# A change to a kernel

A Trainium2 kernel in Tile. Each change is traced through the code before it is run; then its result is given, and at the end why.

## The inputs

From the reference program:

~~~python
kernel_name = 'mk_adj_resnorm_d4_adj_64_d46c98'
~~~

The reference program's inputs, by name, type and shape:

~~~text
x: float32 [3327, 64]
adj: float32 [3327, 3327]
L0_gnn_W: float32 [64, 128]
L1_gnn_weight: float32 [64, 64]
L1_gnn_bias: float32 [64]
L2_gnn_W: float32 [128, 64]
L2_gnn_b: float32 [64]
L3_gnn_weight: float32 [64, 64]
L3_gnn_bias: float32 [64]
~~~

## The kernel

This version passes the check below. Parts that the changes do not touch are left out, as marked.

~~~python
from contextlib import ExitStack
import concourse.bass as bass
import concourse.tile as tile
from concourse import mybir
from concourse._compat import with_exitstack
from concourse.masks import make_identity
FP = mybir.dt.float32
BF = mybir.dt.bfloat16
FR = mybir.dt.float32r
I32 = mybir.dt.int32
U16 = mybir.dt.uint16
U8 = mybir.dt.uint8
AF = mybir.ActivationFunctionType
ALU = mybir.AluOpType
AX = mybir.AxisListType
PSUM = bass.MemoryType.PSUM
N = 3327
P = 128
NB = 26
NP = NB * P
D = 64
CH = 832
HC = CH // 2
NCH = NP // CH
ORDER = (0, 3, 1, 2)
GROUPS = {0: (0, 6), 3: (20, 26), 1: (6, 13), 2: (13, 20)}
ORDER2 = (2, 3, 1, 0)
GROUPS2 = {2: (13, 19), 3: (19, 26), 1: (7, 13), 0: (0, 7)}
GB = 7
PAIRS = [0, 1, 2, 3, 4, 5, 10, 11, 12, 6, 7, 8, 9]
EARLY = 9
LN_EPS = 1e-5
MIN_NORM = 1e-15
MAP_MIN = 1e-15
TANH_CLIP = 1.0 - 1e-5
N0 = 0.25
C1, C2, C3 = 0.666678, 0.39892487, 0.31451103
LN_SHIFT = 40
RSQRT_MAGIC = 1597463007.0
S_FAR = 60.0
F3 = -0.40563387
FD = -1.39663527
FB = 0.04357218
FG = 1.76325574
NEAR_SS = S_FAR * LN_EPS / (1.0 - S_FAR / D) if S_FAR < D else 1e30
MAX_NEIGH = 100
LN2 = 0.6931471805599453
LATE_RANKS = 3
LATE_LAG = 2
L0_SPILL = 6
L0_LAG = 3
L1_ENGINES = "GVGGGV"
L1_AHEAD = 6
L1_LAST = 4
L1_GROUP = 2
OWN1_AT = 3
EPILOGUE1_AT = 7
OWN2_AT = 10
LATE_AT = 3
ORDER3 = (2, 1, 0, 3)
EARLY3 = (7, 8, 9, 10, 11, 12, 4, 5, 6)
LATE3 = (0, 1, 2, 3)
AHEAD3 = (4, 5)
L3_AMONG = {2: (3, 5, 7, 9, 11, 12), 3: (1, 2, 3, 4, 5, 6, 7, 8, 9, 10, 11)}
L3_ENGINES = "SGSGSSGSGSSGSGSGSG" + "SGSGSG" + "SSSSSSSSSSSS" + "SG" * 8
L3_FIRST = 2
M16 = 9
BITS_AHEAD = 2
BITS_AHEAD_WIDE = 6
@with_exitstack
def four_gnn_layers_kernel(
    ctx: ExitStack,
    tc: tile.TileContext,
    x: bass.AP,
    xt: bass.AP,
    adjt: bass.AP,
    w0t: bass.AP,
    w1: bass.AP,
    b1: bass.AP,
    w2: bass.AP,
    b2: bass.AP,
    w3: bass.AP,
    b3: bass.AP,
    out: bass.AP,
):
    nc = tc.nc
    const = ctx.enter_context(tc.tile_pool(name="const", bufs=1))
    nodes = ctx.enter_context(tc.tile_pool(name="nodes", bufs=1))
    small = ctx.enter_context(tc.tile_pool(name="small", bufs=2))
    adjp = ctx.enter_context(tc.tile_pool(name="adjp", bufs=4))
    yp = ctx.enter_context(tc.tile_pool(name="yp", bufs=2))
    w0 = const.tile([D, 2, D], FP, name="w0")
    nc.scalar.dma_start(out=w0, in_=w0t.rearrange("(t k) f -> k t f", t=2))
    ident = const.tile([P, P], FP, name="ident")
    make_identity(nc, ident)
    basis = const.tile([D, D], FP, name="basis")
    nc.gpsimd.memset(basis, -1.0 / 56)
    nc.gpsimd.affine_select(
        out=basis, in_=basis, compare_op=ALU.not_equal, fill=55.0 / 56, base=0,
        pattern=[[-1, D]], channel_multiplier=1,
    )
    nc.gpsimd.memset(basis[0:1, :], 0.125)
    nc.gpsimd.memset(basis[:, 0:1], 0.125)
    def issue_after(ins, other):
        tc.add_manual_dep(
            ins.ins, other.ins.name,
            mybir.DependencyInfo(mybir.DependencyClass.NoSync, mybir.DependencyReason.DATA),
            reason="order",
        )
    def turn(t, dst, behind=None):
        m = const.tile([P, 2], FP, name="turn_m", bufs=2)[0 : t.shape[0], :]
        issued = nc.vector.tensor_reduce(m[:, 0:1], t, axis=AX.X, op=ALU.add)
        if behind is not None:
            issue_after(issued, behind)
        nc.vector.scalar_tensor_tensor(
            m[:, 1:2], m[:, 0:1], -0.125, t[:, 0:1], op0=ALU.mult, op1=ALU.add
        )
        nc.vector.tensor_scalar(m[:, 1:2], m[:, 1:2], 1.0 / 7, None, op0=ALU.mult)
        nc.vector.tensor_scalar(dst[:, 1:D], t[:, 1:D], m[:, 1:2], None, op0=ALU.add)
        return nc.vector.tensor_scalar(dst[:, 0:1], m[:, 0:1], 0.125, None, op0=ALU.mult)
    nc.vector.tensor_add(w0[:, 0, :], w0[:, 0, :], ident[0:D, 0:D])
    w0r = const.tile([D, 2, D], FP, name="w0r")
    for k in range(2):
        turned = turn(w0[:, k, :], w0r[:, k, :])
    w1s = const.tile([D, D], FP, name="w1s")
    w2s = const.tile([D, 2, D], FP, name="w2s")
    w3s = const.tile([P, D], FP, name="w3s")
    b2s = const.tile([1, D], FP, name="b2s")
    bias = {name: const.tile([P, 1, D], FP, name=f"bias_{name}") for name in ("b1", "b3")}
    def load_weights():
        nc.sync.dma_start(out=w1s, in_=w1)
        nc.sync.dma_start(out=w2s, in_=w2.rearrange("(t k) f -> k t f", t=2))
        for h in range(2):
            nc.sync.dma_start(out=w3s[h * D : (h + 1) * D, :], in_=w3)
        nc.sync.dma_start(out=b2s, in_=b2.partition_broadcast(1))
        nc.sync.dma_start(out=bias["b1"][:, 0, :], in_=b1.partition_broadcast(P))
        nc.sync.dma_start(out=bias["b3"][:, 0, :], in_=b3.partition_broadcast(P))
    sign = const.tile([P, 1], FP, name="sign")
    nc.gpsimd.memset(sign, 1.0)
    nc.gpsimd.memset(sign[0:1, :], -1.0)
    nc.gpsimd.memset(sign[D : D + 1, :], -1.0)
    exp_bias = const.tile([P, 1], FP, name="exp_bias")
    nc.gpsimd.memset(exp_bias, 0.5 * LN_SHIFT * 0.6931471805599453)
    ln_eps = const.tile([P, 1], FP, name="ln_eps")
    nc.gpsimd.memset(ln_eps, LN_EPS)
    far_bias = const.tile([P, 1], FP, name="far_bias")
    nc.gpsimd.memset(far_bias, FB - 0.5)
    tri = const.tile([P, P], BF, name="tri")
    nc.gpsimd.memset(tri, -1.0)
    nc.gpsimd.affine_select(
        out=tri, in_=tri, compare_op=ALU.is_gt, fill=0.0, base=0,
        pattern=[[-1, P]], channel_multiplier=1,
    )
    nc.gpsimd.affine_select(
        out=tri, in_=tri, compare_op=ALU.not_equal, fill=float(MAX_NEIGH), base=0,
        pattern=[[-1, P]], channel_multiplier=1,
    )
    nc.gpsimd.memset(tri[:, P - 1 : P], -1.0)
    minus = const.tile([P, P], BF, name="minus")
    nc.gpsimd.memset(minus, -1.0)
    minus_last = const.tile([P, 1], FP, name="minus_last")
    last_bias = const.tile([P, 1], FP, name="last_bias")
    for t, value in ((minus_last, -1.0), (last_bias, 200.0)):
        nc.gpsimd.memset(t, 0.0)
        nc.gpsimd.affine_select(
            out=t, in_=t, compare_op=ALU.not_equal, fill=value, base=1 - P,
            pattern=[[0, 1]], channel_multiplier=1,
        )
    nothing = const.tile([P, 1], FP, name="nothing")
    deg = const.tile([P, NB], FP, name="deg")
    ones = const.tile([P, 1], FP, name="ones")
    nc.gpsimd.memset(ones, 1.0)
    real = const.tile([P, NB], FP, name="real")
    nc.gpsimd.memset(real, 1.0)
    nc.gpsimd.affine_select(
        out=real, in_=real, compare_op=ALU.is_ge, fill=0.0, base=N - 1,
        pattern=[[-P, NB]], channel_multiplier=-1,
    )
    near = const.tile([P, NB], FP, name="near_nodes")
    n_near = const.tile([1, 1], I32, name="n_near")
    om = const.tile([P, NB], FP, name="om")
    scale1 = const.tile([P, NB], FP, name="scale1")
    scale2 = const.tile([P, NB], FP, name="scale2")
    w1r = const.tile([D, D], FP, name="w1r")
    wl1 = const.tile([P, D + 2], FP, name="wl1")
    wl2 = const.tile([P, 2 * D], FP, name="wl2")
    nc.gpsimd.memset(wl1, 0.0)
    nc.gpsimd.memset(wl2, 0.0)
    rank = nodes.tile([P, NCH - 1, NB, CH], U8, name="rank")
    xr = nodes.tile([P, NB, D], FP, name="xr")
    nc.gpsimd.memset(xr[:, :, 0:1], 0.0)
    sums = nodes.tile([P, NP], FP, name="sums")
    xu = nodes.tile([P, NB, D + 2], FP, name="xu")
    uw = nodes.tile([P, 2, NP], FP, name="uw")
    ut, wt = uw[:, 0, :], uw[:, 1, :]
    twice = nodes.tile([P, GB, 2, D], FP, name="twice")
    last_a = nodes.tile([P, CH], FP, name="last_a")
    last_more = nodes.tile([P, CH], U8, name="last_more")
    y_last = nodes.tile([P, GB, D], FP, name="y_last")
    ss_last = nodes.tile([P, GB], FP, name="ss_last")
    x3 = xu[:, :, 0:D]
    last_rank = uw.rearrange("p t n -> p (t n)").bitcast(U8)[:, 0 : NB * CH]
    last_rank = last_rank.rearrange("p (b i) -> p b i", b=NB)
    def load_adj(c, jp, t=None):
        if isinstance(t, list):
            for k in range(2):
                nc.sync.dma_start(out=t[k], in_=adjt[c, 2 * jp + k])
            return t
        if t is None:
            t = adjp.tile([P, 2, CH], FP, name="adj", tag="adj")
        nc.sync.dma_start(out=t, in_=adjt[c, 2 * jp : 2 * jp + 2].rearrange("b p i -> p b i"))
        return t
    class Banks:
        def __init__(self, stack, name):
            self.pool = stack.enter_context(tc.tile_pool(name=name, bufs=1, space=PSUM))
            self.turns = [0, 1, 2]
        def pair(self, which=None):
            if which is None:
                which = self.turns.pop(0)
                self.turns.append(which)
            return self.pool.tile([P, 2, 512], FP, name=f"two{which}", tag=f"two{which}")
        def short(self):
            which = self.turns.pop(0)
            self.turns.insert(1, which)
            return self.pair(which)
        def one(self, which):
            return self.pool.tile([P, 512], FP, name=f"one{which}", tag=f"one{which}")
    def per_block(t, nb, width):
        if len(t.shape) == 3:
            t = t.rearrange("p t c -> p (t c)")
        return t[:, 0 : nb * width].rearrange("p (b f) -> p b f", f=width)
    def col(t, nb, width=D):
        return t[:, 0:nb].unsqueeze(2).to_broadcast([P, nb, width])
    def blocks_of(c, groups=GROUPS):
        return (*groups[c], groups[c][1] - groups[c][0])
    class Work:
        def __init__(self, nb, bank=None):
            self.nb, self.bank, self.tiles = nb, bank, {}
        def __call__(self, name):
            in_psum = ("root", "ss", "s", "a")
            if self.bank is None or name not in in_psum:
                if name not in self.tiles:
                    self.tiles[name] = small.tile([P, GB], FP, name=name, tag=name)
                return self.tiles[name][:, 0 : self.nb]
            k = GB * (D + in_psum.index(name))
            return self.bank[:, k : k + self.nb]
# ... lines 247 to 274 left out
    def all_of(steps):
        while True:
            try:
                next(steps)
            except StopIteration as end:
                return end.value
    def step(steps, behind):
        issued = next(steps, None)
        if issued is None:
            return False
        if behind is not None:
            for ins in issued if isinstance(issued, list) else [issued]:
                issue_after(ins, behind)
        return True
    def sum_of_squares(y, nb, s, alone=False, sq=None, made=None):
        width = y.shape[2]
        if sq is None:
            sq = small.tile([P, GB, D], FP, name="sq", tag="sq", bufs=1)
        if alone:
            nc.vector.tensor_mul(sq[:, 0:nb, 0:width], y, y)
        else:
            squares = nc.scalar.activation(sq[:, 0:nb, 0:width], y, AF.Square)
            if made is not None:
                made.append(squares)
        return nc.vector.tensor_reduce(s, sq[:, 0:nb, 0:width], axis=AX.X, op=ALU.add)
    def variance(s, work):
        v = work("var")
        return v, nc.vector.tensor_scalar(v, s, 1.0 / D, LN_EPS, op0=ALU.mult, op1=ALU.add)
    def deviation(s, work):
        return rsqrt(variance(s, work)[0], work)
    def table_root(s, work, behind=None):
        y, h = work("root"), work("part")
        issued = nc.scalar.activation(y, s, AF.Abs_reciprocal_sqrt, bias=ln_eps, scale=1.0 / D)
        if behind is not None:
            issue_after(issued, behind)
        nc.vector.scalar_tensor_tensor(h, s, D * LN_EPS, y, op0=ALU.add, op1=ALU.mult)
        nc.vector.tensor_mul(h, h, y)
        nc.vector.scalar_tensor_tensor(y, h, -3.0 * D, y, op0=ALU.add, op1=ALU.mult)
        return y
    def table_norm(s, work):
        y, h = work("root"), work("part")
        nc.scalar.activation(y, s, AF.Abs_reciprocal_sqrt)
        nc.vector.tensor_mul(h, s, y)
        nc.vector.tensor_mul(h, h, y)
        nc.vector.scalar_tensor_tensor(h, h, -10.0 / 3, h, op0=ALU.add, op1=ALU.mult)
        nc.vector.scalar_tensor_tensor(y, h, 5.0, y, op0=ALU.add, op1=ALU.mult)
        return y
    def node_tile(name):
        return yp.tile([P, GB, D], FP, name=name, tag="y")
    def keep_sums(c, acc, row, both=False):
        for h in range(2):
            issued = (nc.vector.tensor_copy if both and h == 0 else nc.scalar.copy)(
                sums[row : row + D, bass.ds(c * CH + h * HC, HC)], acc[h * D : (h + 1) * D, 0:HC]
            )
            if h == 0:
                first = issued
        return first
    def halves(t):
        return t.rearrange("p (h c) -> p h c", h=2)
    def aggregate_pair(acc, x, a2, jp, first, last, behind=None):
        for k in (1, 0):
            a = a2[k] if isinstance(a2, list) else a2[:, k, :]
            for h in range(2):
                issued = nc.tensor.matmul(
                    acc[h * D : (h + 1) * D, 0:HC], lhsT=x[:, 2 * jp + k, 0:D],
                    rhs=a[:, bass.ts(h, HC)],
                    start=(first and k == 1), stop=(last and k == 0),
                )
                if behind is not None:
                    issue_after(issued, behind)
        return issued
    class Ranks:
        def __init__(self, rank, mp, masked):
            self.rank, self.mp, self.masked, self.after = rank, mp, masked, None
        def mask(self, jp, a2):
            mask = self.mp.tile([P, 2, CH], U16, name="mask", tag="m16").bitcast(BF)
            if isinstance(a2, list):
                for k, a in enumerate(a2):
                    issued = nc.vector.tensor_scalar(
                        mask[:, k, :], a, 0.0, None, op0=ALU.not_equal
                    )
            else:
                issued = nc.vector.tensor_scalar(mask, a2, 0.0, None, op0=ALU.not_equal)
            self.masked.append([self, jp, mask, False])
            carry(self.masked)
            return issued
    class Places:
        def __init__(self, banks):
            self.banks, self.turn = banks, 0
        def zero(self):
            t = self.free()
            self.turn = 2 - self.turn
            return t
        def one(self):
            return self.banks.pair(1)
        def free(self):
            return self.banks.pair(self.turn)
    def carry(masked):
        if not masked or masked[0][3]:
            return
        ranks, _, mask, _ = masked[0]
        masked[0][3] = True
        if ranks.after is not None:
            last = mask[P - 32 : P, 1, :]
            ranks.carried = nc.vector.scalar_tensor_tensor(
                halves(last), ranks.after[P - 32 : P, :, 0:HC], minus_last[P - 32 : P, :],
                halves(last), op0=ALU.mult, op1=ALU.add,
            )
    def count(masked, places, left=0, behind=None):
        issued = None
        while len(masked) > left:
            ranks, jp, mask, _ = masked.pop(0)
            counts = [places.zero(), places.one()]
# ... lines 388 to 405 left out
    def last_rows(chunks):
        shape = [len(chunks) * NB, CH]
        a, more = last_a[0 : shape[0], :], last_more[0 : shape[0], :]
        nc.gpsimd.memset(more, 200.0)
# ... lines 410 to 418 left out
    def sums0(c, bank):
# ... lines 420 to 427 left out
        rd = small.tile([P, GB], FP, name="rd", tag="rd")
# ... lines 429 to 476 left out
    def finish0(c, bank):
        y, ss = yield from sums0(c, bank)
        yield from features0(c, y, ss, Work(blocks_of(c)[2]), True)
    def transposes0(c, place, behind=None, aside=False, k0=0, k1=GB):
        b0, _, nb = blocks_of(c)
        k1 = min(k1, nb)
        t1 = place if len(place.shape) == 2 else place.rearrange("p t c -> p (t c)")
        for k in range(k0, k1):
            issued = nc.tensor.transpose(
# ... lines 486 to 492 left out
    with ExitStack() as l0s:
        banks = Banks(l0s, "l0psum")
        l0 = l0s.enter_context(tc.tile_pool(name="l0", bufs=1))
        mp = l0s.enter_context(tc.tile_pool(name="l0m", bufs=L0_SPILL + 3))
        places = Places(banks)
        x0w = l0.tile([P, NB, D], FP, name="x0w")
# ... lines 499 to 512 left out
        def later_weights(behind):
            w1h = const.tile([D, D], FP, name="w1h")
            turn(w1s, w1h, behind)
            b1s = const.tile([P, D], FP, name="b1s")
# ... lines 517 to 536 left out
            for t in (w3s, bias["b3"][:, 0, :]):
                mean = const.tile([P, 1], FP, name="mean")[0 : t.shape[0], :]
# ... lines 539 to 541 left out
        def load_xt(cols):
            nc.sync.dma_start(out=ut[0:D, cols], in_=xt[:, cols])
        heads = {12: (24, 26), 11: (20, 24), 9: (13, 20), 6: (6, 13), 2: (0, 6)}
        first = GROUPS[3][0] * P
        load_xt(slice(first, NP))
        loaded = {jp: load_adj(ORDER[0], jp) for jp in (12, 11, 10)}
        load_xt(slice(0, first))
        masked, issued, counted, side = [], None, None, None
        for n, c in enumerate(ORDER):
# ... lines 551 to 554 left out
            for jp in reversed(range(NB // 2)):
                owned = None
                if n == 0 and jp in heads:
                    owned = own_features(*heads[jp], issued if jp < 11 else None)
                a2 = loaded.pop(jp) if n == 0 and jp in loaded else load_adj(c, jp)
                issued = aggregate_pair(
                    acc, x0w, a2, jp, jp == NB // 2 - 1, jp == 0, counted or owned
# ... lines 562 to 567 left out
                counted = count(masked, places, left, issued)
                if side is not None and jp < NB // 2 - 1:
                    on_array = jp == NB // 2 - 2
                    if not step(side, (counted or issued) if on_array else mask if ranks else None):
                        side = None
                        transposes0(ORDER[n - 1], places.free(), counted or issued, True)
                        if n == NCH - 1:
                            nc.scalar.activation(nothing, wt[:, GROUPS[ORDER[n - 1]][0] * P].unsqueeze(1), AF.Tanh)
                if n == 0 and jp == 7:
                    load_weights()
                if n == 0 and jp == 2:
                    later_weights(mask)
            keep_sums(c, acc, 0, n == NCH - 1)
            assert side is None
            if n < NCH - 1:
                side = finish0(c, banks.one(n % 2))
            else:
                last_group = all_of(sums0(c, banks.one(n % 2)))
        first_pairs = [
            load_adj(ORDER[0], PAIRS[k], sums[:, bass.ts(k, 2 * CH)].rearrange(
                "p (b i) -> p b i", b=2
            ))
# ... lines 590 to 592 left out
        nearest = small.tile([P, 1], FP, name="nearest", tag="nearest")
        nc.vector.tensor_reduce(nearest, near, axis=AX.X, op=ALU.add)
        vote = banks.one(NCH % 2)
        nc.tensor.matmul(vote[0:1, 0:1], lhsT=nearest, rhs=ones, start=True, stop=True)
        nc.vector.tensor_copy(n_near, vote[0:1, 0:1])
    def adj_pairs(there):
        for c in ORDER:
            for jp in PAIRS:
                yield c, jp, there.pop(0) if there else load_adj(c, jp)
    def finish1(c, y, work):
        in_steps = c != ORDER[-1]
# ... lines 604 to 622 left out
    def layer1_far(banks):
        with tc.tile_pool(name="l1w", bufs=1) as wp:
            def tile_p():
                return wp.tile([P, CH], FP, name="p", tag="p", bufs=4)
            def tile_s():
                return wp.tile([P, CH], FP, name="s", tag="s", bufs=L1_AHEAD + 3)
            def far_v(c, jb, after):
                v = banks.pair()
                for h in range(2):
                    rows = slice(h * D, (h + 1) * D)
                    issued = nc.tensor.matmul(
                        v[:, h, 0:HC], lhsT=wt[rows, bass.ts(jb, P)],
                        rhs=ut[rows, bass.ds(c * CH + h * HC, HC)], start=True, stop=True,
                    )
                    if after is not None:
                        issue_after(issued, after)
                return v[:, :, 0:HC], issued
# ... lines 640 to 647 left out
                    def last():
                        return nc.vector.scalar_tensor_tensor(
                            halves(s), v, FG, halves(p), op0=ALU.add, op1=ALU.mult
                        )
# ... lines 652 to 656 left out
            def far_aggregate(jb, s, acc, first, last, after):
                for h in range(2):
                    issued = nc.tensor.matmul(
                        acc[h * D : (h + 1) * D, 0:HC], lhsT=xu[:, jb, 0:D],
                        rhs=s[:, bass.ts(h, HC)], start=first, stop=last,
                    )
                    if after is not None and h == 0:
                        issue_after(issued, after)
                return issued
            def keep1(c, acc):
                keep_sums(c, acc, D)
                last = c == ORDER[-1]
                for h in range(2) if last else range(1):
                    cols = bass.ds(c * CH + h * HC, HC) if last else bass.ts(c, CH)
                    (nc.vector if last else nc.gpsimd).tensor_mul(
                        sums[0:D, cols], sums[D : 2 * D, cols], ut[D : 2 * D, cols]
                    )
            def own1(c, bank, ks, after):
                b0, b1_, nb = blocks_of(c)
                for k in ks:
                    if k < nb:
                        issued = nc.tensor.matmul(
                            per_block(bank, nb, D)[:, k, :], lhsT=ut[0:D, bass.ts(b0 + k, P)],
                            rhs=w1r, start=True, stop=True,
                        )
                        issue_after(issued, after)
            def epilogue1(c, bank, which, after=None):
# ... lines 684 to 693 left out
                u = small.tile([P, GB], FP, name="u1", tag="u1")
# ... lines 695 to 697 left out
                z = wp.tile([P, GB, D], FP, name="z1", tag="z")[:, 0:nb, :]
# ... lines 699 to 713 left out
            pairs = adj_pairs(first_pairs)
            waiting, last, side, total, summed, kept = [], None, None, NCH * NB, None, {}
            for start in range(0, total + L1_AHEAD, L1_GROUP):
                group = range(start, start + L1_GROUP)
                made = []
                for i in group:
                    if i < total:
                        if i % 2 == 0:
                            c, jp, a2 = next(pairs)
                            if c == ORDER[-1] and jp in PAIRS[EARLY:]:
                                kept[jp] = a2
                        jb = 2 * jp + i % 2
# ... lines 726 to 729 left out
                for i in group:
                    p_issued, next_last = None, None
                    if made:
                        k, jb, v, a = made.pop(0)
                        assert k == i
                        engine = L1_ENGINES[i % len(L1_ENGINES)] if i < total - L1_LAST else "V"
                        s, next_last, p_issued = far_factors(v, a, engine)
                        waiting.append((jb, s))
# ... lines 738 to 742 left out
                    if i == total - 1:
                        loading = load_ahead2(lambda k: tile_p() if k < 4 else tile_s())
                        loaded2 = next(loading)
                    if late is not None and i >= LATE_AT and not step(late, p_issued):
                        late = None
                        late_at = i
                    if late is None and i in (late_at, late_at + 2):
                        k0, k1 = (0, 4) if i == late_at else (4, GB)
                        transposes0(ORDER[-1], banks.one(1), v_issued, False, k0, k1)
                    n, j = divmod(i - L1_AHEAD, NB)
                    if n > 0 and OWN1_AT <= j + 1 < OWN1_AT + 4:
                        if j + 1 == OWN1_AT:
                            own = banks.one((n - 1) % 2)
                        k = 2 * (j + 1 - OWN1_AT)
                        own1(ORDER[n - 1], own, (k, k + 1), v_issued)
                    if n > 0 and j + 1 == EPILOGUE1_AT:
                        side = epilogue1(ORDER[n - 1], own, None)
                        step(side, v_issued)
                    elif side is not None and not step(
                        side, p_issued if p_issued is not None else issued
                    ):
                        side = None
                for i in group:
                    n, j = divmod(i - L1_AHEAD, NB)
                    if n < 0 or n >= NCH:
                        continue
                    if j == 0:
# ... lines 770 to 779 left out
    def layer1_near():
# ... lines 781 to 783 left out
        with tc.tile_pool(name="l1", bufs=1) as l1, tc.tile_pool(
            name="l1w", bufs=2
        ) as wp, tc.tile_pool(name="l1y", bufs=1) as yp, tc.tile_pool(
            name="l1pair", bufs=2, space=PSUM
        ) as pp, tc.tile_pool(name="l1acc", bufs=1, space=PSUM) as accp, tc.tile_pool(
            name="l1ep", bufs=2, space=PSUM
        ) as epp:
            xn = xu
            lden = l1.tile([D + 2, NP], FP, name="lden")
            rhs1, ld2 = ut[0 : D + 2, :], wt[0 : D + 2, :]
            for c in ORDER:
# ... lines 795 to 797 left out
                s = small.tile([P, GB], FP, name="s", tag="s")
# ... lines 799 to 803 left out
                xb = yp.tile([P, GB, D + 2], FP, name="xb", tag="m1")
# ... lines 805 to 807 left out
                for k0 in range(0, nb, 4):
                    kn = min(4, nb - k0)
                    cols = bass.ds((b0 + k0) * P, kn * P)
                    t1 = epp.tile([P, 512], FP, name="t1", tag="ep")
                    t2 = epp.tile([P, 512], FP, name="t2", tag="ep")
# ... lines 813 to 821 left out
            def pair_norms(c, jb, h):
                den = wp.tile([P, HC], FP, name="den", tag="den")
                d2 = wp.tile([P, HC], FP, name="d2", tag="d2")
                cols = bass.ds(c * CH + h * HC, HC)
                pd = pp.tile([P, 512], FP, name="pd", tag="pd")
                pn = pp.tile([P, 512], FP, name="pn", tag="pn")
# ... lines 828 to 835 left out
                p = wp.tile([P, HC], FP, name="p", tag="p")
                nc.gpsimd.tensor_mul(p, d2, den)
                q = wp.tile([P, HC], FP, name="q", tag="q")
                nc.scalar.activation(q, p, AF.Ln, scale=float(2.0**LN_SHIFT))
                return den, d2, p, q
            def pair_factors(den, d2, p, q):
                nc.scalar.activation(q, q, AF.Exp, bias=exp_bias, scale=-0.5)
                t = wp.tile([P, HC], FP, name="t", tag="t")
                nc.scalar.activation(t, q, AF.Square)
                nc.vector.tensor_mul(t, t, p)
                nc.vector.scalar_tensor_tensor(q, t, -3.0, q, op0=ALU.add, op1=ALU.mult)
                nc.vector.scalar_tensor_tensor(d2, d2, -0.5, q, op0=ALU.mult, op1=ALU.mult)
                nc.vector.tensor_scalar_min(den, d2, TANH_CLIP)
                return den, q, p, t
            def aggregate(jb, h, n, q, p, t, a, acc, first, last):
# ... lines 851 to 853 left out
                z = wp.tile([P, HC], FP, name="z", tag="z", bufs=1)
                nc.scalar.activation(z, n, AF.Square)
                s = wp.tile([P, HC], FP, name="s", tag="s")
# ... lines 857 to 860 left out
                near = wp.tile([P, HC], U8, name="near", tag="near")
# ... lines 862 to 868 left out
            def epilogue1(c):
# ... lines 870 to 873 left out
                pm = epp.tile([P, 512], FP, name="pm", tag="ep")
# ... lines 875 to 879 left out
                m = yp.tile([P, GB, D + 2], FP, name="m1", tag="m1")[:, 0:nb, :]
                nc.scalar.copy(m, pm)
                u = small.tile([P, GB], FP, name="u1", tag="u1")
                xm = small.tile([P, GB], FP, name="xm", tag="xm")
# ... lines 884 to 895 left out
                aggt = yp.tile([D, GB * P], FP, name="aggt", tag="xm")
                for k0 in range(0, nb, 4):
                    kn = min(4, nb - k0)
                    pt = epp.tile([P, 512], FP, name="pt", tag="ep")
# ... lines 900 to 902 left out
                pv = per_block(epp.tile([P, 512], FP, name="pv", tag="ep"), nb, D)
# ... lines 904 to 912 left out
            for c in ORDER:
                acc = accp.tile([P, 2, 512], FP, name="acc1", tag="acc")
                normed, factored = None, None
                steps = [(2 * jp + k, h) for jp in PAIRS for k in range(2) for h in range(2)]
                for i in range(len(steps) + 2):
                    last = factored
                    factored = normed and pair_factors(*normed)
                    normed = pair_norms(c, *steps[i]) if i < len(steps) else None
                    if last:
                        jb, h = steps[i - 2]
                        if (i - 2) % 4 == 0:
                            a2 = next(pairs)[2]
                        aggregate(
                            jb, h, *last, a2[:, jb % 2, bass.ts(h, HC)], acc, i - 2 < 2,
                            i - 2 >= len(steps) - 2,
                        )
                for h in range(2):
# ... lines 930 to 934 left out
    def half_of(t, k):
        return t[:, bass.ts(k, 2 * CH)].rearrange("p (b i) -> p b i", b=2)
    def load_ahead2(more):
        def load(k, t):
            return load_adj(ORDER2[0], PAIRS[k], t)
        loaded = [load(k, half_of(*t)) for k, t in enumerate(((ut, 0), (wt, 0), (wt, 1)))]
        yield loaded
        places = [[more(2 * i + k) for k in range(2)] for i in range(4)]
        loaded += [load(3 + k, t) for k, t in enumerate((*places, half_of(ut, 1)))]
        yield
        loaded.append(load(8, half_of(ut, 0)))
    def begin2(banks, loading, loaded, behind):
        next(loading)
        acc = banks.pair(banks.turns[0])[:, 0, :]
        rows = last_rows([(c, rank[:, c]) for c in ORDER2 if c != LATE_RANKS])
        next(rows)
        for i in range(EARLY):
            aggregate_pair(acc, xr, loaded[i], PAIRS[i], i == 0, False, behind)
            if i == 0:
                all_of(loading)
        return acc, rows
    def layers_2_and_3(banks, acc, done, rows, there):
        with tc.tile_pool(name="l2m", bufs=M16) as mp, tc.tile_pool(name="late", bufs=1) as late:
            parts = late.tile([P, NB, 2 * D], FR, name="parts")
            def prologue2(c, behind):
                b0, b1_, nb = blocks_of(c, GROUPS2)
                cols = bass.ds(b0 * P, nb * P)
                pt = banks.pair(2).rearrange("p t c -> p (t c)")
                for k in range(nb):
                    issued = nc.tensor.transpose(pt[0:D, bass.ts(k, P)], xr[:, b0 + k, :], ident)
                    issue_after(issued, behind)
                nc.scalar.copy(sums[0:D, cols], pt[0:D, 0 : nb * P])
                nc.gpsimd.memset(sums[0:1, cols], 1.0)
                x2 = twice[:, 0:nb, 0, :]
                m = small.tile([P, GB], FP, name="x2_m", tag="x2_m")
                xs = xr[:, b0:b1_, 1:D]
                issued = nc.vector.tensor_reduce(m[:, 0:nb], xs, axis=AX.X, op=ALU.add)
                if c == ORDER2[0]:
                    issue_after(issued, done)
                nc.vector.tensor_scalar(x2[:, :, 0], m[:, 0:nb], 0.125, None, op0=ALU.mult)
                nc.vector.tensor_scalar(m[:, 0:nb], m[:, 0:nb], -1.0 / 56, None, op0=ALU.mult)
                issued = nc.vector.tensor_tensor(x2[:, :, 1:D], xs, col(m, nb, D - 1), op=ALU.add)
                return x2, issued
            def epilogue2(c, x2, behind=None):
                b0, b1_, nb = blocks_of(c, GROUPS2)
                work, alone, table = Work(nb), c == ORDER2[-1], c == ORDER2[0]
                pb = per_block(banks.pair(2), nb, 2 * D)
                for k in range(nb):
                    issued = nc.tensor.matmul(
                        pb[:, k, :], lhsT=sums[:, bass.ts(b0 + k, P)], rhs=wl2, start=True, stop=True
                    )
                    if behind is not None:
                        issue_after(issued, behind)
                y = node_tile("y2")[:, 0:nb, :]
                nc.vector.tensor_tensor(y, pb[:, :, D : 2 * D], col(scale2[:, b0:b1_], nb), op=ALU.mult)
                nc.vector.tensor_tensor(y, y, pb[:, :, 0:D], op=ALU.add)
                nc.vector.tensor_scalar_max(y, y, 0.0)
                ss = work("ss")
                sum_of_squares(y, nb, ss, alone)
                m = small.tile([P, GB], FP, name="ln_m", tag="ln_m")
                nc.vector.tensor_reduce(m[:, 0:nb], y, axis=AX.X, op=ALU.add)
                nc.vector.tensor_scalar(m[:, 0:nb], m[:, 0:nb], 1.0 / D, None, op0=ALU.mult)
                aside = nc.vector if alone else nc.gpsimd
                aside.tensor_tensor(y, y, col(m, nb), op=ALU.subtract)
                nc.vector.tensor_scalar_max(ss, ss, 1e-24)
                r, k = (table_norm(ss, work), 0.375) if table else (rsqrt(ss, work), 1.0)
                nc.vector.scalar_tensor_tensor(y, y, k, col(r, nb), op0=ALU.mult, op1=ALU.mult)
                aside.tensor_add(y, y, x2)
                ss = work("ss")
                summed.append(sum_of_squares(y, nb, ss, alone))
                r, k = (table_root(ss, work), -0.5 / D) if table else (deviation(ss, work), 1.0)
                copy = nc.vector.tensor_copy if alone else nc.scalar.copy
                for k0, k1 in ((0, 3), (3, nb)) if alone else ((0, nb),):
                    xs = x3[:, b0 + k0 : b0 + k1, :]
                    first = nc.vector.scalar_tensor_tensor(
                        xs, y[:, k0:k1, :], k, col(r[:, k0:k1], k1 - k0), op0=ALU.mult, op1=ALU.mult
                    )
                    if k0 > 0:
                        issue_after(first, issued)
                    hi, lo = (parts[:, b0 + k0 : b0 + k1, bass.ts(i, D)] for i in range(2))
                    copy(hi, xs)
                    issued = nc.vector.tensor_sub(lo, xs, hi.bitcast(FP))
                xs = x3[:, b0:b1_, :]
                aside.tensor_tensor(
                    xs, xs, bias["b3"].to_broadcast([P, nb, D]), op=ALU.add
                )
                return issued
            acc3, begun, bits_of, bits_made, ranks_of, issued3 = {}, set(), {}, [], {}, []
            summed = []
            held = {"m16": [], "adj": []}
            def free(tag, count):
                owners, bufs = held[tag], {"m16": M16, "adj": 4}[tag]
                turns = range(len(owners) - bufs, len(owners) - bufs + count)
                return all(t < 0 or owners[t] < len(issued3) for t in turns)
            def hold(tag, k):
                held[tag].append(k)
            def expand(behind=None):
                k = len(bits_made)
                if k >= len(pieces):
                    return False
                c, jp = pieces[k]
                engine = L3_ENGINES[k]
                whole = k >= wide and free("adj", 1)
                narrow = (engine == "G") + 2 * (not whole)
                if narrow and not free("m16", narrow):
                    return False
                bits_made.append(k)
                src = last_rank if c == LATE_RANKS else rank[:, c]
                src = src[:, 2 * jp : 2 * jp + 2, :]
                if engine == "G":
                    exponents = mp.tile([P, 2, CH], U16, name="exponents", tag="m16")
                    hold("m16", k)
                    issued = nc.vector.tensor_scalar(exponents, src, 128.0, None, op0=ALU.mult)
                    if behind is not None:
                        issue_after(issued, behind[engine])
                        behind[engine] = issued
                if whole:
                    t = adjp.tile([P, 2, CH], FR, name="bits", tag="adj")
                    hold("adj", k)
                    made = [(t, slice(0, 2))]
                    bits_of[k] = [t[:, b, :] for b in range(2)]
                else:
                    bits_of[k] = [mp.tile([P, CH], FR, name="bits", tag="m16") for _ in range(2)]
                    hold("m16", k), hold("m16", k)
                    made = [(t, b) for b, t in enumerate(bits_of[k])]
                for t, b in made:
                    if engine == "G":
                        nc.gpsimd.tensor_scalar(
                            t, exponents[:, b, :].bitcast(BF), 1.0, 1.0, op0=ALU.mult, op1=ALU.mult
                        )
                    else:
                        issued = nc.scalar.activation(
                            t, src[:, b, :], AF.Exp, bias=-127.0 * LN2, scale=LN2
                        )
                        if k == last_widened and b != 0:
                            nc.scalar.activation(nothing, ones, AF.Abs_reciprocal_sqrt)
                        if behind is not None:
                            issue_after(issued, behind[engine])
                            behind[engine] = issued
                return True
            def piece(k, behind=None):
                if not acc3:
                    for which in range(2):
                        two = banks.pair(which)
                        acc3[ORDER3[which]] = [two[:, h, :] for h in range(2)]
                    last = {"G": ranks_of[LATE_RANKS].carried, "S": ranks_of[LATE_RANKS].made}
                    held["m16"] += [1] * 2 * len(AHEAD3)
                    for _ in range(L3_FIRST):
                        expand(last)
                    step(late_rows, last["G"])
                    all_of(late_rows)
                while len(bits_made) < k + 1 + (BITS_AHEAD_WIDE if k >= wide else BITS_AHEAD):
                    if not expand():
                        break
                c, jp = pieces[k]
                if c not in acc3:
                    if c == ORDER3[2]:
                        acc3[c] = [banks.one(h) for h in range(2)]
                    else:
                        two = banks.pair(2)
                        acc3[c] = [two[:, h, :] for h in range(2)]
                bits, last = bits_of.pop(k), jp == LATE3[-1]
                for b in range(2):
                    for h in range(2):
                        issued = nc.tensor.matmul(
                            acc3[c][h][:, 0:HC],
                            lhsT=parts[:, 2 * jp + b, :],
                            rhs=bits[b][:, bass.ts(h, HC)],
                            start=(c not in begun and b == 0),
                            stop=(last and b == 1),
                        )
                        if behind is not None:
                            issue_after(issued, behind)
                begun.add(c)
                issued3.append(k)
                return issued
            def keep_sums3(c):
                for h in range(2):
                    (nc.scalar.copy if h else nc.vector.tensor_copy)(
                        sums[:, bass.ds(c * CH + h * HC, HC)], acc3[c][h][:, 0:HC]
                    )
            def epilogue3(b0, b1_, bank, behind, made):
                nb = b1_ - b0
                pt = per_block(bank, nb, D)
                for k in range(nb):
                    issued = nc.tensor.matmul(
                        pt[:, k, :], lhsT=sums[:, bass.ts(b0 + k, P)], rhs=w3s,
                        start=True, stop=True,
                    )
                    if behind is not None:
                        issue_after(issued, behind)
                y = node_tile("y3")[:, 0:nb, :]
                nc.vector.scalar_tensor_tensor(
                    y, pt, float(2.0 ** (127 - MAX_NEIGH)), x3[:, b0:b1_, :],
                    op0=ALU.mult, op1=ALU.add,
                )
                work = Work(nb)
                ss = work("ss")
                held["adj"].append(-1)
                o = adjp.tile([P, 2, CH], FP, name="o", tag="adj").rearrange("p t c -> p (t c)")
                o = o[:, 0 : 2 * GB * D].rearrange("p (b f) -> p b f", f=D)
                sum_of_squares(y, nb, ss, sq=o[:, GB : 2 * GB, :], made=made)
                yield
                if any(bank is last for last in acc3[ORDER3[-1]]):
                    r, k = table_root(ss, work, made[-1]), -0.5 / D
                else:
                    r, k = deviation(ss, work), 1.0
                o = o[:, 0:nb, :]
                nc.vector.scalar_tensor_tensor(o, y, k, col(r, nb), op0=ALU.mult, op1=ALU.mult)
                full = min(b1_, N // P)
                nc.sync.dma_start(
                    out=out[b0 * P : full * P, :].rearrange("(c p) d -> p c d", p=P),
                    in_=o[:, 0 : full - b0, :],
                )
                if full < b1_:
                    nc.sync.dma_start(out=out[full * P : N, :], in_=o[0 : N - full * P, nb - 1, :])
            early, wide = ORDER3[0:2], sum(map(len, L3_AMONG.values()))
            pieces = [(c, jp) for jp in EARLY3 for c in early]
            pieces += [(c, jp) for c in ORDER3[2:] for jp in EARLY3]
            left3 = len(pieces)
            last_widened = max(k for k, engine in enumerate(L3_ENGINES) if engine == "S")
            pieces += [(c, jp) for c in ORDER3 for jp in LATE3]
            ahead = [half_of(wt, k) for k in range(2)] + [
                [mp.tile([P, CH], FP, name="a1", tag="m16") for _ in range(2)] for _ in range(2)
            ]
            ahead = {
                (1, k): load_adj(ORDER2[1], NB // 2 - 1 - k, t) for k, t in enumerate(ahead)
            }
            k, made = 0, None
            for n, c in enumerate(ORDER2):
                if n > 0:
                    acc = banks.one(n % 2)
                if c == LATE_RANKS:
                    places, masked = Places(banks), []
                    ranks = ranks_of[c] = Ranks(last_rank, mp, masked)
                    order = list(reversed(range(NB // 2)))
                else:
                    ranks, order = None, PAIRS
                counted = None
                for i, jp in enumerate(order):
                    if n == 0 and i < EARLY:
                        continue
                    if n == 0 and jp in there:
                        a2 = there.pop(jp)
                    elif (n, i) in ahead:
                        a2 = ahead.pop((n, i))
                    else:
                        a2 = load_adj(c, jp)
                    issued = aggregate_pair(acc, xr, a2, jp, i == 0, i == NB // 2 - 1, counted)
                    if n == 1 and i == 0:
                        made = epilogue2(ORDER2[0], x2, issued)
                        ready = x3[:, GROUPS2[ORDER2[0]][0], 0:1]
                        nc.scalar.activation(nothing, ready, AF.Exp, scale=0.0)
                    if ranks:
                        mask = ranks.mask(jp, a2)
                        for k3 in AHEAD3 if i == NB // 2 - 1 else ():
                            t = [mp.tile([P, CH], FP, name="a1", tag="m16") for _ in range(2)]
                            ahead[n + 1, k3] = load_adj(ORDER2[n + 1], PAIRS[k3], t)
                        counted = count(masked, places, min(LATE_LAG, jp), issued)
                    if i == OWN2_AT:
                        x2, based = prologue2(c, issued)
                        if n == 0:
                            step(rows, based)
                            all_of(rows)
                    if i in L3_AMONG.get(n, ()):
                        counted = piece(k, issued)
                        k += 1
                if ranks:
                    late_rows = last_rows([(c, last_rank)])
                    next(late_rows)
                copied = keep_sums(c, acc, D, n > 0)
                if made is not None and n > 0:
                    issue_after(copied, made)
                if n > 0:
                    made = epilogue2(c, x2)
            while k < left3:
                piece(k)
                k += 1
            for n in range(NCH + 1):
                for i in range(len(LATE3)):
                    if n < NCH:
                        issued = piece(k)
                        k += 1
                    if n > 0 and i == (1 if n < NCH else 0):
                        c = ORDER3[n - 1]
                        b0, b1_, nb = blocks_of(c, GROUPS2)
                        halves3 = ((b0, b0 + 3), (b0 + 3, b1_)) if n == NCH else ((b0, b1_),)
                        made, ends = [], []
                        for half, blocks in enumerate(halves3):
                            ends.append(epilogue3(
                                *blocks, acc3[c][half], issued if n < NCH else None, made
                            ))
                            next(ends[-1])
                        for end in ends:
                            all_of(end)
                if n < NCH:
                    keep_sums3(ORDER3[n])
    some_near = nc.values_load(n_near[0:1, 0:1], min_val=0, max_val=NP)
    with tc.If(some_near == 0) as cmp:
        with ExitStack() as arm:
            banks = Banks(arm, "psum_far")
            layers_2_and_3(banks, *layer1_far(banks))
    with cmp.Else():
        done = layer1_near()
        with ExitStack() as arm:
            banks = Banks(arm, "psum_near")
            with tc.tile_pool(name="l2a_near", bufs=8) as more:
                loading = load_ahead2(lambda k: more.tile([P, CH], FP, name="ahead", tag="ahead"))
                acc, rows = begin2(banks, loading, next(loading), None)
            layers_2_and_3(banks, acc, done, rows, {})
def kernel(**inputs):
    import numpy as _np
    import concourse.bacc as _bacc
    import concourse.tile as _tile
    from concourse import mybir as _mybir
    from concourse.bass_utils import run_bass_kernel_spmd as _run
    x = _np.asarray(inputs["x"])
    adj = _np.asarray(inputs["adj"])
    xp = _np.zeros((NP, D), x.dtype)
    xp[:N] = x
    adjt = _np.zeros((NP, NP), adj.dtype)
    adjt[:N, :N] = adj.T
    given = {
        "x": xp,
        "xt": xp.T,
        "adjt": adjt.reshape(NB, P, NCH, CH).transpose(2, 0, 1, 3),
        "w0t": _np.asarray(inputs["L0_gnn_W"]).T,
        "w1": inputs["L1_gnn_weight"],
        "b1": inputs["L1_gnn_bias"],
        "w2": inputs["L2_gnn_W"],
        "b2": inputs["L2_gnn_b"],
        "w3": inputs["L3_gnn_weight"],
        "b3": inputs["L3_gnn_bias"],
    }
    nc = _bacc.Bacc("TRN2", target_bir_lowering=False, num_devices=1)
    arrays, args = {}, []
    for name, a in given.items():
        a = _np.ascontiguousarray(a)
        arrays[f"in_{name}_dram"] = a
        args.append(
            nc.dram_tensor(
                f"in_{name}_dram", a.shape, _mybir.dt.from_np(a.dtype), kind="ExternalInput"
            ).ap()
        )
    args.append(nc.dram_tensor("out_0_dram", (N, D), FP, kind="ExternalOutput").ap())
    with _tile.TileContext(nc) as tc:
        four_gnn_layers_kernel(tc, *args)
    r = _run(nc, [arrays], core_ids=[0])
    return r.results[0]["out_0_dram"]
~~~

## The check

Each version is built for the chip and then run in the instruction-level simulator with its race detector on. The run must end, and the outputs must be finite and agree with the reference within bounds. A version can fail by a data race, a semaphore race, a deadlock, NaN or inf, wrong values, a read of memory that it has not written, or a refusal by the build. The simulator fills memory that was never written with NaN and refuses most reads of bytes that still belong to an earlier tile. Tile gives a tile its slot at its first write; tiles of one tag take their slots in the order in which the code first writes them, while other ready work may be reordered; a deadlock over slots is found when the kernel is built. The race detector takes semaphore waits and drains, with what follows from them, as order. Queue order serves between TensorE's matmuls and transposes, except in the row-tile case below; on another engine it does not order a compute instruction's write after an earlier compute instruction's read, whatever the distance. It also counts as data races, when nothing orders them, two engines on one PSUM bank and 32-partition quadrant, reads included; two matmuls from different row tiles of one tiling mode into one bank and quadrant; and two Pool instructions in which different Q7 cores both read or both write the same 16 partitions, the cores being counted from each operand's start partition. A wait on an engine's compute instruction covers its earlier compute instructions. Most reads of SBUF or PSUM bytes last written under another tensor's name are refused, padding included.

## Change 1, to the kernel above

~~~diff
--- before.py
+++ after.py
@@ -62,11 +62,12 @@
 LATE3 = (0, 1, 2, 3)
 AHEAD3 = (4, 5)
 L3_AMONG = {2: (3, 5, 7, 9, 11, 12), 3: (1, 2, 3, 4, 5, 6, 7, 8, 9, 10, 11)}
-L3_ENGINES = "SGSGSSGSGSSGSGSGSG" + "SGSGSG" + "SSSSSSSSSSSS" + "SG" * 8
+L3_ENGINES = "SGSGSSGSGSSGSGSGSG" + "SGSGSG" + "SSSGSSSSSSSS" + "SG" * 8
 L3_FIRST = 2
 M16 = 9
 BITS_AHEAD = 2
-BITS_AHEAD_WIDE = 6
+BITS_AHEAD_WIDE = 8
+LEAD3 = 3
 @with_exitstack
 def four_gnn_layers_kernel(
     ctx: ExitStack,
@@ -1083,7 +1084,8 @@
                         expand(last)
                     step(late_rows, last["G"])
                     all_of(late_rows)
-                while len(bits_made) < k + 1 + (BITS_AHEAD_WIDE if k >= wide else BITS_AHEAD):
+                ahead3 = BITS_AHEAD if k < wide - LEAD3 else BITS_AHEAD_WIDE
+                while len(bits_made) < k + 1 + ahead3:
                     if not expand():
                         break
                 c, jp = pieces[k]
~~~

### Trace

1. The hunks.
- Hunk 1a: `L3_ENGINES` third segment, fourth letter S to G; index 18+6+3 = 27. Piece 27 gains an `exponents` tile (tag m16), a VectorE `tensor_scalar` and GpSimd `tensor_scalar` writes in place of ScalarE `Exp`.
- Hunk 1b: `BITS_AHEAD_WIDE` 6 to 8; new `LEAD3 = 3`.
- Hunk 2: the wide lookahead starts at `k >= wide - LEAD3`; touches tags m16 (9 slots) and adj (4 slots), `held`, `free`.

2. Numbers. `wide` = 6+11 = 17, so the switch is at k = 14. `pieces` holds 18+18+16 = 52; the string has 18+6+12+16 = 52 letters. `last_widened` stays 50. For n=3, i=1..11 gives k=6..16: k=14, 15, 16 fall at i=9, 10, 11 of the last layer-2 chunk.

3. Engines: 13 G, 14 S, 15 G, 16 S, 17 G, 18 S, 19 G, 20 S, 21 G, 22 S. At k=13 pieces up to 15 exist. At k=14 the target is 23. Piece 16 is narrow: two m16 tiles. Pieces 17 upward may be `whole`, taking an `adj` tile, when `free("adj", 1)`.

4. Does `free("adj")` see the `load_adj` tiles? `held["adj"]` starts empty and only `hold("adj", k)` and `epilogue3` add to it, so the first four turns give `t < 0` and are free. In the old code: k=14 makes 16, k=15 makes 17 (whole, at i=10), k=16 makes 18 (whole, at i=11). Then `load_adj` at i=11 and i=12 needs adj slots with one, then two, held by bits: enough of four remain.

5. New code at k=14 (`issued3` length 14). m16 test for piece 16: `held["m16"]` has 4 entries of owner 1, then S adds 2, G adds 3. Owners ending at piece 15: 12 S (2), 13 G (3), 14 S (2), 15 G (3). The last nine: 12 once, 13×3, 14×2, 15×3. Piece 16 needs two: owners 12 and 13, both below 14: free. Check the string: "SGSGSSGSGSSGSGSGSG" has index 11 G, 12 S, 13 G, 14 S, 15 G, 16 S, 17 G, agreeing with step 3.

6. Last nine now: 13,13,14,14,15,15,15,16,16. Piece 17: whole, G, narrow 1; owner 13 < 14: free; adj holds [17]. Piece 18: whole, S, narrow 0; adj [17,18]. Piece 19: whole, G; the next m16 owner is 13: free; adj [17,18,19]. Piece 20: whole, S; `turns` starts at 3−4 = −1: free; adj [17,18,19,20]. Piece 21: adj owner 17 is not below 14, so narrow 3; m16 owner 14 is not below 14: `expand` returns False.

7. All four adj slots are now taken at i=9 by bits of pieces 17 to 20. Their readers are the `acc3` matmuls of `piece(17..20)`, traced only in `while k < left3`, after the n=3 loop.

8. Do later adj tiles come between? For n=3, `ahead` holds only (3,4) and (3,5) from `AHEAD3`, so i=10, 11, 12 call `load_adj(c, jp)` with `adjp.tile(..., tag="adj")`. Tiles of one tag are first written in code order, so the i=10 load gets its slot after the four bits tiles, and needs one of them released, that is, after the matmuls of piece 17 or later.

9. Can piece 17 run before the i=10 load? It is `pieces[17]` = (c=1, jp=6), `lhsT=parts[:, 12:14, :]`. Block 12 comes from `GROUPS2[1]` = (7,13), block 13 from `GROUPS2[2]`; both are written by earlier epilogues, so data alone does not block it. Its accumulator `acc3[1]` is also written by earlier pieces: pieces with c=1 are the odd ones, so piece 15 writes the same PSUM tile earlier in trace order and piece 17 follows it (write after write on `acc3[c][h]`). Piece 15 is called at i=10 as `piece(k, issued)`, and `issue_after(issued, behind)` puts its matmuls behind the `aggregate_pair` matmul that reads the i=10 `a2`.

10. The cycle: load i=10 needs an adj slot; slot needs piece 17's matmuls; these follow piece 15; piece 15 follows the aggregate of i=10; that needs the load. The other slots: piece 18 is (0, 7), `acc3[0] = banks.one(h)`; `banks.one(1)` is the n=3 `acc`, released only after i=12 and `keep_sums`, so its h=1 matmuls wait on the same loads. Piece 19 is (0, 8) and 20 is (0, 9), on the same banks. No slot can come free.

11. Remaining places. Piece 27 as G uses the same operands as other G pieces (U8 in, U16 out, SBUF for GpSimd), and `free("m16")` counts its extra tile. Pool sizes are unchanged. The bodies of `count` and `last_rows` are partly left out and do not enter the cycle.

12. Weighing. The slot cycle of step 10 holds on every schedule and is expected to be found when the kernel is built, before any race or value fault could arise. The forecast is a deadlock over the adj slots.

Verdict before the run: it deadlocks (chance of passing: 6 in 100).

### Result

The version deadlocked.

~~~text
DeadlockException: Deadlock detected!
Tile adj_3959 (needed by I-3960, InstDMACopy from kernel.py::212) is waiting for a slot of tag 'adj' (without tag= or offset=, a tile's tag is its name) of pool 'adjp' (bufs=4); all of that tag's slots are held by bits_3945, bits_3947, bits_3951, bits_3953.
Tile one1_4078 (needed by I-4080, InstMatmult from kernel.py::1101) is waiting for a slot of tag 'one1' (without tag= or offset=, a tile's tag is its name) of pool 'psum_far' (bufs=1); all of that tag's slots are held by one1_3806.
Tile bits_4073 (needed by I-4075, InstActivation from kernel.py::1067) is waiting for a slot of tag 'm16' of pool 'l2m' (bufs=9); all of that tag's slots are held by bits_3925, bits_3926, bits_3939, bits_3940, bits_3992, bits_3993, bits_3996, bits_3997, exponents_4069.
If the tiles on a line above must be live at the same time, raise bufs= for their tag or give some of them another tag.
  line 1282, in kernel: with _tile.TileContext(nc) as tc:
~~~

## Trying a fix

Step 10 found this cycle. `adj_3959` is the load at i=10 (line 212); `bits_3945`, `bits_3947`, `bits_3951` and `bits_3953` are pieces 17 to 20, holding all four `adj` slots. The `one1` and `m16` lines are matmuls and bits that queue behind it. A repair must leave slots for three loads.

~~~diff
--- before.py
+++ after.py
@@ -1037,4 +1037,5 @@
                 engine = L3_ENGINES[k]
                 whole = k >= wide and free("adj", 1)
+                whole = whole and (len(issued3) >= wide or len(held["adj"]) < 2)
                 narrow = (engine == "G") + 2 * (not whole)
                 if narrow and not free("m16", narrow):
~~~

Until 17 pieces are issued, only pieces 17 and 18 take `adj` slots; the loads at i=10 to 12 share two slots, each freed by an earlier aggregate. Pieces 19 and 20 fall back to `m16`: 19 fits at k=15 on owners 13, 14, 14, and 20 at k=16 on 15, 15. No tile space is added. The risk left is the deeper lookahead of 8 around the `o` tiles, but their slots wait only on pieces that do not need `o`. Chance of passing: 85 in 100.

The patched version passed the check.

The run confirms that capping early `adj` bits at two removes the deadlock; the patched version was not run on a chip. The patch cures the fault and gives up part of the lead: at k = 14 pieces 19 and 20 are no longer made, and they follow at k = 15 and 16 in `m16` tiles. The count in `free` still ignores `load_adj` tiles, a place to mend. The hunks of change 1 were run only together, so no run shows what either does alone.

## Why change 1 failed

The rule comes from the code and the message: tag `adj` has `bufs=4`, its tiles are first written in code order, and `free("adj", 1)` counts only `held["adj"]`, which `load_adj` never enters. Before the change, only pieces 17 and 18 had adj slots before the load of i = 12, which left two slots to the loads.

On a chip. The build stops while the instructions are being ordered, so no program exists and nothing reaches a chip.

The trace in hindsight. Steps 6 to 8 decided it: four adj slots taken at i = 9 with three loads still to come. Step 10's cycle and its `banks.one(1)` wait match the message.

Step 8 is false in "`ahead` holds only (3,4) and (3,5)". `LATE_RANKS` = 3 is `ORDER2[1]`, so n = 1 and the keys `ahead[n + 1, k3]` are (2,4) and (2,5); for n = 3 `ahead` is empty. The loads at i = 10, 11, 12 still go through `load_adj`, so the conclusion stands.

Piece 27 as G, cleared in step 11, stands in the patched version.

To carry over. When a lookahead is lengthened or started earlier and its tiles share a pool tag with loads that the hand-kept slot count (`held`) does not record, count the tag's slots at the new start point. Then check whether any later-traced load of that tag must finish before the holders' readers can run.
